# A change to a kernel

A Trainium2 kernel in raw Bass. Each change is traced through the code before it is run; then its result is given, and at the end why.

## The inputs

From the reference program:

~~~python
kernel_name = 'mk_conv_seq_d2_conv_nchw256_e588f0'
~~~

The reference program's inputs, by name, type and shape:

~~~text
x: float32 [8, 256, 128, 128]
L0_conv_pw1_w: float32 [256, 256]
L0_conv_pw1_b: float32 [256]
L0_conv_fc1_w: float32 [512, 256]
L0_conv_fc1_b: float32 [512]
L0_conv_fc2_w: float32 [256, 512]
L0_conv_fc2_b: float32 [256]
L0_conv_off_w: float32 [6, 256]
L0_conv_off_b: float32 [6]
L0_conv_dw3: float32 [256, 1, 3, 3]
L0_conv_dw5: float32 [256, 1, 5, 5]
L0_conv_dw7: float32 [256, 1, 7, 7]
L0_conv_pw_w: float32 [256, 768]
L0_conv_pw_b: float32 [256]
L1_conv_w_in: float32 [16, 256]
L1_conv_w_out: float32 [256, 16]
~~~

## The kernel

This version passes the check below. Parts that the changes do not touch are left out, as marked.

~~~python
from contextlib import ExitStack
import numpy as np
import concourse.bass as bass
from concourse import mybir
F32 = mybir.dt.float32
F16 = mybir.dt.float16
ALU = mybir.AluOpType
ACT = mybir.ActivationFunctionType
AX = mybir.AxisListType
P = 128
B, C = 8, 256
KH = C // P
PIX = P * P
ROWS = 4
CHUNK = ROWS * P
NCH = P // ROWS
XSLOTS = 4
PAD = 3
YP = P + 2 * PAD
TAP_ROWS = [(0, 3), (-1, 3), (1, 3), (-2, 2), (2, 2), (-3, 1), (3, 1)]
TSLOTS = sum(k for _, k in TAP_ROWS)
TCOLS = TSLOTS * P
PERIOD = 8
VCH = 4
NV = P // VCH
HID = 2 * C
M = 16
NBINS = 180
OUT3 = 3 * P
OHU = 16
NOH = P // OHU
PW_SCALE = 64.0
SATURATED = 16.63553
XQ = 3 * NCH
FD, FA = 38, 3
LP, LA, LD = 30, 18, 75
def build(nc, t):
    with ExitStack() as ctx:
        def sb(name, shape, dt=F32):
            return ctx.enter_context(nc.sbuf_tensor(name, shape, dt))
        def sem(name):
            return ctx.enter_context(nc.semaphore(name))
        names = ["w1T", "b1col", "fc1b", "fc2bB", "offT", "offbB", "pwT", "pwb", "winT",
                 "dft_fwd", "dft_c", "dft_s", "dft_ns", "inv_cs", "inv_nsc", "inv_c", "inv_ns",
                 "ident", "lower", "theta", "gain_lo", "gain_d", "high16", "band", "istap", "binrow", "centers"]
        k = {}
        for name in names:
            src = t[name]
            k[name] = sb("k_" + name, list(src.shape), F16 if name == "band" else F32)
        b1h = sb("b1h", [1, CHUNK], F16)
        b1l = sb("b1l", [1, CHUNK], F16)
        ones16 = sb("ones16", [P, P], F16)
        ones = sb("ones", [P, P])
        wo16 = sb("wo16", [3 * M, C], F16)
        wol = sb("wol", [3 * M, C], F16)
        zeros16 = sb("zeros16", [1, NBINS], F16)
        arena = sb("arena", [P, 2 * P * YP], F16)
        hT = [arena[:, i * P * YP:(i + 1) * P * YP].rearrange("p (c y) -> p c y", y=YP) for i in range(2)]
        work2 = sb("work2", [P, 2 * 2 * TCOLS + 4 * OUT3 * 2], F16)
        toep = [[work2[:, (2 * u + h) * TCOLS:(2 * u + h + 1) * TCOLS] for h in range(2)] for u in range(2)]
        gst0 = 4 * TCOLS
        gst = [work2[:, gst0 + 2 * OUT3 * s:gst0 + 2 * OUT3 * (s + 1)].bitcast(F32) for s in range(4)]
        MP = M * P
        f1 = work2[:, 0:4 * MP].bitcast(F32).rearrange("p (m c) -> p m c", m=M)
        mag_a = work2[:, 0:2 * MP].bitcast(F32)
        mag_b = work2[:, 2 * MP:4 * MP].bitcast(F32)
        gn = work2[:, 0:8 * P].bitcast(F32).rearrange("p (i u) -> p i u", i=4)
        bins = work2[0:1, 4 * MP:4 * MP + 14 * (NBINS + 2)].bitcast(F32).rearrange("p (i b) -> p i b", i=7)
        b1row = work2[0:1, 0:2 * CHUNK].bitcast(F32)
        woT = work2[0:3 * M, 2 * CHUNK:2 * CHUNK + 2 * C].bitcast(F32)
        G = ROWS * OUT3
        work3 = sb("work3", [P, 8 * G], F16)
        gl = [work3[:, 2 * G * g:2 * G * (g + 1)].bitcast(F32) for g in range(2)]
        gh = [work3[:, 4 * G + G * g:4 * G + G * (g + 1)] for g in range(2)]
        glo = [work3[:, 6 * G + G * g:6 * G + G * (g + 1)] for g in range(2)]
        f2 = work3[:, 0:4 * MP].bitcast(F32).rearrange("p (r m u) -> p r m u", r=2, m=M)
        FC = 2 * KH * HID
        fc1T = work3[:, 4 * MP:4 * MP + FC].bitcast(F32).rearrange("p (h o) -> p h o", h=KH)
        fc2T = work3[:, 4 * MP + FC:4 * MP + 2 * FC].bitcast(F32).rearrange("p (h o) -> p h o", h=HID // P)
        at = [0]
        def temp(*shape):
            size = int(np.prod(shape))
            a = work3[:, at[0]:at[0] + 2 * size].bitcast(F32)
            at[0] += 2 * size
            return a.rearrange("p (a b) -> p a b", a=shape[0]) if len(shape) == 2 else a
        hidb, g2b, pwm = temp(HID // P, P), temp(KH, P), temp(3, C)
        z, zm, gt, eq, zd = temp(C), temp(C), temp(C), temp(C), temp(P)
        assert at[0] <= 4 * MP
        work4 = sb("work4", [P, 2 * MP], F16)
        xproj = work4[:, :].bitcast(F32).rearrange("p (m y) -> p m y", m=M)
        enh_hl = work4[:, :].rearrange("p (t m x) -> p t m x", t=2, m=M)
        onehot = [sb(f"onehot{i}", [P, OHU, NBINS], F16) for i in range(2)]
        enh_in = [sb(f"enh_in{i}", [3 * M, 2 * CHUNK], F16) for i in range(2)]
        vbase = [sb(f"vbase{i}", [P, VCH, TSLOTS, PERIOD]) for i in range(2)]
        vsum = sb("vsum", [P, VCH, TSLOTS, PERIOD])
        vhl = [[sb(f"v{'hl'[h]}{i}", [P, VCH, TSLOTS, PERIOD], F16) for h in range(2)] for i in range(2)]
        xr = [sb(f"xr{s}", [P, KH, CHUNK]) for s in range(XSLOTS)]
        yst = [sb(f"yst{s}", [P, KH, CHUNK]) for s in range(2)]
        relu_out = sb("relu_out", [P, 2, CHUNK], F16)
# ... lines 100 to 117 left out
        R = sb("R", [P, TSLOTS])
# ... lines 119 to 130 left out
        ps = [ctx.enter_context(nc.psum_tensor(f"ps{i}", [P, 512], F32)) for i in range(8)]
        g_dram = nc.dram_tensor("conv_out", [P, P, OUT3], F32, kind="Internal").ap()
        y_dram = nc.dram_tensor("block_out", [KH, P, PIX], F32, kind="Internal").ap()
        e_dram = nc.dram_tensor("enhanced", [2 * M, P, P], F16, kind="Internal").ap()
        x_in_d, out_d = t["x"], t["out"]
        consts_in = sem("consts_in")
        setup = sem("setup")
        x_in = [sem(f"x_in{s}") for s in range(XSLOTS)]
        x_used = sem("x_used")
        ha_ready, ha_out = sem("ha_ready"), sem("ha_out")
        hb_ready, hi_done, lo_done = sem("hb_ready"), sem("hi_done"), sem("lo_done")
        fc_pe, fc_act, fc_dve = sem("fc_pe"), sem("fc_act"), sem("fc_dve")
        v_in = [sem(f"v_in{i}") for i in range(2)]
        v_step = sem("v_step")
        t_ready = sem("t_ready")
        conv_ready, conv_out = sem("conv_ready"), sem("conv_out")
        g_out = [sem(f"g_out{s}") for s in range(4)]
        g_in = [sem(f"g_in{s}") for s in range(2)]
        gh_done, glo_done = sem("gh_done"), sem("glo_done")
        xb_done, pw_ready = sem("xb_done"), sem("pw_ready")
        y_out = [sem(f"y_out{s}") for s in range(2)]
        xp_ready, xp_out = sem("xp_ready"), sem("xp_out")
        oh_in = [sem(f"oh_in{i}") for i in range(2)]
        ms_done, hist_done = sem("ms_done"), sem("hist_done")
        fcw_in = sem("fcw_in")
        l_pe, l_act, l_dve = sem("l_pe"), sem("l_act"), sem("l_dve")
        e_out, e_in = sem("e_out"), [sem(f"e_in{i}") for i in range(2)]
        mix_ready, mix_out = sem("mix_ready"), sem("mix_out")
        passed = {e: sem("passed_" + e) for e in ("sp", "pool", "dve", "pe")}
        SETUP = 13
        CX, C2, CV = XSLOTS, 2, 2 * VCH
        XI = 16 * XQ // XSLOTS
        XI1 = 16 * NCH // XSLOTS
        YI = 16 * NCH
        J4 = NCH // 4
        VS = 3 * NV
        block = ctx.enter_context(nc.Block())
        @block.sync
        def _(sp):
            for name in names:
                sp.dma_start(k[name][:], t[name]).then_inc(consts_in, 16)
            sp.dma_start(b1row, t["b1row"]).then_inc(consts_in, 16)
            sp.dma_start(woT, t["woT"]).then_inc(consts_in, 16)
            def load_x(n, phase, j, s):
                sp.wait_ge(x_used, n * XQ + j * 4 + (phase * NCH + 1 + s))
                src = x_in_d[bass.ds(n, 1), :, :, bass.ds((j * 4 + s) * CHUNK, CHUNK)].rearrange("n h p x -> p (n h) x")
                sp.dma_start(xr[s][:], src).then_inc(x_in[s], 16)
            def phase_a(n, onehots):
                sp.wait_ge(pw_ready, n * NCH + C2)
                sp.sem_inc(passed["sp"], 1)
                sp.dma_start(fc1T, t["fc1T"]).then_inc(fcw_in, 16)
                sp.dma_start(fc2T, t["fc2T"]).then_inc(fcw_in, 16)
                with sp.Fori(0, J4 // 2) as jj:
                    for i in range(2):
                        if onehots:
                            load_onehot(n, jj, i)
                        for s in range(XSLOTS):
                            sp.wait_ge(hb_ready, n * NCH + jj * 8 + (4 * i + s + 1))
                            sp.sem_inc(passed["sp"], 1)
                            load_x(n, 0, jj * 2 + i, s)
                sp.wait_ge(hb_ready, n * NCH + (NCH + CX))
                sp.wait_ge(x_used, n * XQ + (CX + NCH))
                sp.sem_inc(passed["sp"], 1)
            def load_onehot(n, jj, i):
                sp.wait_ge(hist_done, (n - 1) * NOH + jj * 2 + (i + 1))
                sp.sem_inc(passed["sp"], 1)
                sp.dma_start(onehot[i][:], t["onehot"][:, bass.ds((jj * 2 + i) * OHU, OHU), :]).then_inc(oh_in[i], 16)
            def load_enhanced(j, i):
                px = bass.ds((j * 4 + 2 * i) * CHUNK, 2 * CHUNK)
                sp.dma_start(enh_in[i][0:2 * M, :], e_flat[:, px]).then_inc(e_in[i], 16)
                sp.dma_start(enh_in[i][2 * M:3 * M, :], e_flat[0:M, px]).then_inc(e_in[i], 16)
            def load_y(n, j, s):
                sp.wait_ge(x_used, n * XQ + j * 4 + (NCH + 1 + s))
                sp.sem_inc(passed["sp"], 1)
                sp.dma_start(xr[s][:], y_dram[:, :, bass.ds((j * 4 + s) * CHUNK, CHUNK)].rearrange("h p x -> p h x"))\
                    .then_inc(x_in[s], 16)
            def store_out(n, j, s):
                sp.wait_ge(x_used, n * XQ + j * 4 + (NCH + CX + 1 + s))
                sp.sem_inc(passed["sp"], 1)
                sp.dma_start(out_d[bass.ds(n - 1, 1), :, :, bass.ds((j * 4 + s) * CHUNK, CHUNK)]
                             .rearrange("n h p x -> p (n h) x"), yst[s % 2][:]).then_inc(y_out[s % 2], 16)
            def start_mix(n):
                for i in range(2):
                    sp.wait_ge(y_out[i], (n - 1) * YI + (YI // 2 + 16))
                    sp.sem_inc(passed["sp"], 1)
                for s in range(4):
                    load_y(n, 0, s)
                sp.wait_ge(l_dve, (n - 1) * LD + LD)
                sp.wait_ge(l_act, (n - 1) * LA + LA)
                sp.sem_inc(passed["sp"], 1)
                sp.dma_start(e_dram.rearrange("m y x -> y m x"), enh_hl.rearrange("p t m x -> p (t m) x"))\
                    .then_inc(e_out, 16)
                sp.wait_ge(e_out, (n - 1) * 16 + 16)
                sp.sem_inc(passed["sp"], 1)
                for i in range(2):
                    load_enhanced(0, i)
            def mix_group(n, j, s, more):
                store_out(n, j, s)
                if more:
                    load_y(n, j + 1, s)
                    if s % 2:
                        sp.wait_ge(mix_ready, (n - 1) * NCH + j * 4 + (s + 1))
                        sp.sem_inc(passed["sp"], 1)
                        load_enhanced(j + 1, s // 2)
            def conv_group(n, j, g):
                for s in range(4):
                    sp.wait_ge(conv_out, n * P + j * 16 + (4 * g + s + 1 + C2))
                    sp.dma_start(g_dram[bass.ds(j * 16 + (4 * g + s), 1)].rearrange("c y f -> (c y) f"), gst[s])\
                        .then_inc(g_out[s], 16)
            def phase_c(n, mix):
                if mix:
                    start_mix(n)
                with sp.Fori(0, J4 - 1) as j:
                    for g in range(4):
                        conv_group(n, j, g)
                        if mix:
                            mix_group(n, j, g, True)
                for g in range(4):
                    conv_group(n, J4 - 1, g)
                    if mix:
                        mix_group(n, J4 - 1, g, False)
            def phase_d(n):
                for s in range(4):
                    sp.wait_ge(g_out[s], n * (16 * P // 4) + 16 * (P // 4 + 1))
                sp.wait_ge(x_used, n * XQ + (CX + 2 * NCH))
                sp.sem_inc(passed["sp"], 1)
                def load_d(j, s):
                    sp.wait_ge(glo_done, n * NCH + j * 4 + (s + 1))
                    sp.sem_inc(passed["sp"], 1)
                    sp.dma_start(gl[s % 2].rearrange("p (y f) -> p y f", y=ROWS),
                                 g_dram[:, bass.ds((j * 4 + s) * ROWS, ROWS), :]).then_inc(g_in[s % 2], 16)
                    load_x(n, 2, j, s)
                def store_y(j, s):
                    sp.wait_ge(x_used, n * XQ + j * 4 + (s + 1 + 2 * NCH + CX))
                    sp.sem_inc(passed["sp"], 1)
                    sp.dma_start(y_dram[:, :, bass.ds((j * 4 + s) * CHUNK, CHUNK)].rearrange("h p x -> p h x"),
                                 yst[s % 2][:]).then_inc(y_out[s % 2], 16)
                load_d(0, 0)
                load_d(0, 1)
                with sp.Fori(0, J4 - 1) as j:
                    for s in range(4):
                        load_d(j + (s + 2) // 4, (s + 2) % 4)
                        store_y(j, s)
                for s in range(4):
                    if s < 2:
                        load_d(J4 - 1, s + 2)
                    store_y(J4 - 1, s)
            e_flat = e_dram.rearrange("m y x -> m (y x)")
            phase_a(0, False)
            for s in range(XSLOTS):
                sp.sem_inc(x_in[s], XI1)
            phase_c(0, False)
            phase_d(0)
            with sp.Fori(1, B) as n:
                phase_a(n, True)
                phase_c(n, True)
                phase_d(n)
            with sp.Fori(0, NOH // 2) as jj:
                for i in range(2):
                    load_onehot(B, jj, i)
            for s in range(XSLOTS):
                sp.sem_inc(x_in[s], XI1)
            start_mix(B)
            with sp.Fori(0, J4 - 1) as j:
                for g in range(4):
                    mix_group(B, j, g, True)
            for g in range(4):
                mix_group(B, J4 - 1, g, False)
            for s in range(2):
                sp.wait_ge(y_out[s], 16 + B * YI)
        @block.gpsimd
        def _(pool):
            PL = nc.gpsimd
            pool.sem_inc(glo_done, C2)
            pool.sem_inc(v_step, 1)
            for h in range(2):
                PL.memset(hT[h][:, :, 0:PAD], 0.0).then_inc(setup, 1)
                PL.memset(hT[h][:, :, PAD + P:YP], 0.0).then_inc(setup, 1)
            def split_taps(n, c, i):
                step = n * VS + c * 6 + 3 * i
                pool.wait_ge(v_step, step + 1)
                pool.sem_inc(passed["pool"], 1)
                pool.dma_start(vbase[i][:], t["taps"][:, bass.ds((c * 2 + i) * VCH, VCH), :, :]).then_inc(v_in[i], 16)
                pool.wait_ge(v_in[i], n * (16 * NV // 2) + c * 16 + 16)
                PL.tensor_tensor(vsum[:], vbase[i][:], shifts[:].unsqueeze(1).to_broadcast([P, VCH, TSLOTS, PERIOD]),
                                 ALU.add).then_inc(v_step, 1)
                pool.wait_ge(t_ready, n * P + c * (2 * VCH) + (i * VCH + CV - VCH))
                pool.wait_ge(v_step, step + 2)
                pool.sem_inc(passed["pool"], 1)
                PL.tensor_copy(vhl[i][0][:], vsum[:]).then_inc(v_step, 1)
                pool.wait_ge(v_step, step + 3)
                PL.tensor_tensor(vhl[i][1][:], vsum[:], vhl[i][0][:], ALU.subtract).then_inc(v_step, 1)
            def add_block(n, j, s):
                pool.wait_ge(mix_out, (n - 1) * NCH + j * 4 + (s + 1 + C2))
                pool.wait_ge(x_in[s], n * XI + j * 16 + (XI1 + 16))
                PL.tensor_tensor(yst[s % 2][:], yst[s % 2][:], xr[s][:], ALU.add).then_inc(x_used, 1)
            def phase_c(n, mix):
                pool.wait_ge(fc_dve, n * FD + 32)
                pool.sem_inc(passed["pool"], 1)
                split_taps(n, 0, 0)
                split_taps(n, 0, 1)
                with pool.Fori(0, J4 - 1) as j:
                    for i in range(2):
                        split_taps(n, j * 2 + (i + 1), 0)
                        split_taps(n, j * 2 + (i + 1), 1)
                        if mix:
                            add_block(n, j, 2 * i)
                            add_block(n, j, 2 * i + 1)
                split_taps(n, NV // 2 - 1, 0)
                split_taps(n, NV // 2 - 1, 1)
                if mix:
                    for s in range(4):
                        add_block(n, J4 - 1, s)
            def phase_d(n):
                with pool.Fori(0, J4) as j:
                    for s in range(4):
                        pool.wait_ge(gh_done, n * NCH + j * 4 + (s + 1))
                        PL.tensor_tensor(glo[s % 2], gl[s % 2], gh[s % 2], ALU.subtract).then_inc(glo_done, 1)
            phase_c(0, False)
            phase_d(0)
            with pool.Fori(1, B) as n:
                phase_c(n, True)
                phase_d(n)
            with pool.Fori(0, J4) as j:
                for s in range(4):
                    add_block(B, j, s)
        @block.scalar
        def _(act):
            S = nc.scalar
            for s in range(4):
                act.sem_inc(g_out[s], 16)
            for s in range(2):
                act.sem_inc(y_out[s], 16)
            act.sem_inc(ha_out, C2)
            act.sem_inc(conv_out, C2)
            act.sem_inc(mix_out, C2)
            act.wait_ge(consts_in, 16 * (len(names) + 2))
            S.copy(b1h[:, :], b1row).then_inc(setup, 1)
            S.copy(wo16[:, :], woT).then_inc(setup, 1)
            act.wait_ge(setup, SETUP)
            def flat(ap):
                return ap.rearrange("p m c -> p (m c)")
            def phase_a(n):
                with act.Fori(0, NCH // 2) as j:
                    for s in range(2):
                        act.wait_ge(ha_ready, n * NCH + j * 2 + (s + 1))
                        act.wait_ge(ha_out, n * NCH + j * 2 + (s + 1))
                        S.activation(relu_out[:, s, :], ps[s][:, :], ACT.Relu, bias=k["b1col"][:, 1:2],
                                     accum_out=relu_hi[:, bass.ds(j * 2 + s, 1)]).then_inc(ha_out, 1)
                        act.wait_ge(hb_ready, n * NCH + j * 2 + (s + 1 + CX))
                        S.activation(
                            hT[0][:, :, bass.ds((j * 2 + s) * ROWS + PAD, ROWS)].rearrange("p c y -> p y c"),
                            ps[2 + s][:, :].rearrange("p (y c) -> p y c", y=ROWS), ACT.Relu).then_inc(hi_done, 1)
            def phase_b(n):
                act.wait_ge(fc_dve, n * FD + 25)
                S.activation(offt[:, :], off[:, :], ACT.Tanh).then_inc(fc_act, 1)
                act.wait_ge(fc_act, n * FA + 1)
                S.activation(th[:, 0:3], offt[:, 0:3], ACT.Tanh, scale=0.5).then_inc(fc_act, 1)
                S.activation(th[:, 3:6], offt[:, 3:6], ACT.Tanh).then_inc(fc_act, 1)
            def mix_group(n, j, g):
                act.wait_ge(mix_ready, (n - 1) * NCH + j * 4 + (g + 1))
                act.wait_ge(y_out[g % 2], (n - 1) * YI + j * 32 + (YI // 2 + 16 * (g // 2 + 1)))
                for h in range(KH):
                    ins = S.copy(yst[g % 2][:, h, :], ps[4 + 2 * (g % 2) + h][:, :])
                ins.then_inc(mix_out, 1)
            def phase_c(n, mix):
                with act.Fori(0, J4) as j:
                    for g in range(4):
                        for s in range(4):
                            act.wait_ge(conv_ready, n * P + j * 16 + (4 * g + s + 1 + C2))
                            act.wait_ge(g_out[s], n * (16 * P // 4) + j * 64 + 16 * (g + 1))
                            S.copy(gst[s], ps[s % 2][:, 0:OUT3]).then_inc(conv_out, 1)
                        if mix:
                            mix_group(n, j, g)
            def phase_d(n):
                with act.Fori(0, J4) as j:
                    for s in range(4):
                        g = s % 2
                        act.wait_ge(g_in[g], n * (16 * NCH // 2) + j * 32 + 16 * (s // 2 + 1))
                        act.wait_ge(pw_ready, n * NCH + j * 4 + (s + 1))
                        S.copy(gh[g], gl[g]).then_inc(gh_done, 1)
                        act.wait_ge(x_in[s], n * XI + j * 16 + (2 * XI1 + 16))
                        for h in range(KH):
                            S.activation(xr[s][:, h, :], xr[s][:, h, :], ACT.Identity,
                                         bias=k["pwb"][:, h:h + 1]).then_inc(xb_done, 1)
            def phase_e1(n):
                for g in range(0, 8, 2):
                    act.wait_ge(l_pe, n * LP + (g + 1))
                    S.copy(flat(f1[:, 2 * g:2 * g + 2, :]), ps[g % 4][:, :]).then_inc(l_act, 1)
                for g in range(4):
                    act.wait_ge(l_pe, n * LP + (9 + 2 * g))
                    S.copy(flat(f2[:, 0, 4 * g:4 * g + 4, :]), ps[4 + g % 2][:, :]).then_inc(l_act, 1)
                act.wait_ge(l_act, n * LA + 8)
                act.wait_ge(l_pe, n * LP + 16)
                S.activation(mag_a, flat(f2[:, 0, :, :]), ACT.Square).then_inc(l_act, 1)
                act.wait_ge(l_dve, n * LD + 10)
                S.activation(mag_b, mag_a, ACT.Sqrt).then_inc(l_act, 1)
            def phase_e2(n):
                for g in range(0, 8, 2):
                    act.wait_ge(l_pe, n * LP + (19 + g))
                    S.copy(flat(f1[:, 2 * g:2 * g + 2, :]), ps[g % 4][:, :]).then_inc(l_act, 1)
                for g in range(4):
                    act.wait_ge(l_pe, n * LP + (27 + g))
                    S.copy(flat(enh_hl[:, 0, 4 * g:4 * g + 4, :]), ps[4 + g % 3][:, :]).then_inc(l_act, 1)
            phase_a(0)
            phase_b(0)
            phase_c(0, False)
            phase_d(0)
            phase_e1(0)
            with act.Fori(1, B) as n:
                phase_a(n)
                phase_e2(n - 1)
                phase_b(n)
                phase_c(n, True)
                phase_d(n)
                phase_e1(n)
# ... lines 447 to 451 left out
        def _(dve):
            V = nc.vector
            dve.sem_inc(x_used, CX)
            dve.sem_inc(lo_done, C2)
            dve.sem_inc(t_ready, CV)
            dve.sem_inc(xp_out, C2)
            V.memset(ones[:, :], 1.0).then_inc(setup, 1)
            V.memset(ones16[:, :], 1.0).then_inc(setup, 1)
# ... lines 460 to 466 left out
            def flat(ap):
                return ap.rearrange("p m c -> p (m c)")
            def histogram_piece(n, jj, i):
                piece = magm[:, bass.ds((jj * 2 + i) * OHU, OHU)]
                dve.wait_ge(hist_done, n * NOH + jj * 2 + (i + 1))
                V.tensor_copy(ms[i][:, :, 0], piece).then_inc(ms_done, 1)
                dve.wait_ge(ms_done, n * (2 * NOH) + jj * 4 + (2 * i + 1))
                V.tensor_tensor(ms[i][:, :, 1], piece, ms[i][:, :, 0], ALU.subtract).then_inc(ms_done, 1)
# ... lines 475 to 491 left out
            def phase_b(n):
                steps = [0]
                def fc(ins):
                    steps[0] += 1
                    ins.then_inc(fc_dve, 1)
                    dve.wait_ge(fc_dve, n * FD + steps[0])
                def fc_products(i):
                    dve.wait_ge(fc_pe, n * 6 + i)
                dve.wait_ge(x_used, n * XQ + (CX + NCH))
                fc(V.tensor_reduce(xsum[:, :], xs[:, :, :], AX.X, ALU.add))
                dve.wait_ge(ha_out, n * NCH + (NCH + C2))
                fc(V.tensor_reduce(g2[:, 1:2], relu_hi[:, :], AX.X, ALU.add))
                fc_products(2)
# ... lines 505 to 536 left out
                for q, rows_q in (3, 3), (2, 2), (1, 2):
                    fc(V.tensor_copy(R[:, at:at + rows_q * q].rearrange("p (a q) -> p a q", q=q),
                                     rq[:, 0:q].unsqueeze(1).to_broadcast([P, rows_q, q])))
                    at += rows_q * q
                fc(V.tensor_tensor(shifts[:], R[:, :].unsqueeze(2).to_broadcast([P, TSLOTS, PERIOD]), k["istap"][:], ALU.mult))
                fc(V.tensor_scalar(sc[:, :], s1p[:, :], mask[:, 0:1], PW_SCALE, ALU.mult, ALU.mult))
                for q in range(3):
                    fc(V.tensor_scalar(pwm[:, q, :], k["pwT"][:, q, :], sc[:, q:q + 1], None, ALU.mult))
                fc(V.tensor_copy(pwh[:, :, :], pwm))
                fc(V.tensor_tensor(pwl[:, :, :], pwm, pwh[:, :, :], ALU.subtract))
                assert steps[0] == FD, steps
            def phase_c(n):
                dve.sem_inc(passed["dve"], 1)
                with dve.Fori(0, NV // 2) as c:
                    for i in range(2):
                        dve.wait_ge(v_step, n * VS + c * 6 + (3 * i + 4))
                        for ci in range(VCH):
                            u = ci % 2
                            dve.wait_ge(conv_ready, n * P + c * (2 * VCH) + (i * VCH + ci + 1))
                            for h in range(2):
                                ins = V.tensor_tensor(
                                    toep[u][h].rearrange("p (t a r) -> p t a r", t=TSLOTS, r=PERIOD),
                                    vhl[i][h][:, ci, :, :].unsqueeze(2).to_broadcast([P, TSLOTS, P // PERIOD, PERIOD]),
                                    k["band"][:].rearrange("p (a r) -> p a r", r=PERIOD).unsqueeze(1)
                                    .to_broadcast([P, TSLOTS, P // PERIOD, PERIOD]), ALU.mult)
                            ins.then_inc(t_ready, 1)
            def phase_d(n):
                def block_sum(j, s):
                    g = s % 2
                    dve.wait_ge(pw_ready, n * NCH + j * 4 + (s + 1 + C2))
                    dve.wait_ge(xb_done, n * (KH * NCH) + j * 8 + KH * (s + 1))
                    dve.wait_ge(y_out[g], n * YI + j * 32 + 16 * (s // 2 + 1))
                    dve.wait_ge(xp_ready, n * NCH + j * 4 + (s + 1))
                    for h in range(KH):
                        ins = V.scalar_tensor_tensor(out=yst[g][:, h, :], in0=ps[2 * g + h][:, :], scalar=1.0 / PW_SCALE,
                                                     in1=xr[s][:, h, :], op0=ALU.mult, op1=ALU.add)
                    ins.then_inc(x_used, 1)
                def project_out(j, s):
                    dve.wait_ge(xp_ready, n * NCH + j * 4 + (s + 1 + C2))
                    V.tensor_copy(xproj[:, :, bass.ds((j * 4 + s) * ROWS, ROWS)].rearrange("p m y -> p y m"),
                                  ps[4 + s % 2][:, 0:ROWS * M].rearrange("p (y m) -> p y m", y=ROWS)).then_inc(xp_out, 1)
                block_sum(0, 0)
                with dve.Fori(0, J4 - 1) as j:
                    for s in range(4):
                        block_sum(j + (s + 1) // 4, (s + 1) % 4)
                        project_out(j, s)
                for s in range(4):
                    if s < 3:
                        block_sum(J4 - 1, s + 1)
                    project_out(J4 - 1, s)
            done = [0]
            def st(n, ins):
                done[0] += 1
                ins.then_inc(l_dve, 1)
            def link(n, ins):
                st(n, ins)
                dve.wait_ge(l_dve, n * LD + done[0])
# ... lines 594 to 607 left out
            def phase_e2(n):
                done[0] = 12
                def ln(ins):
                    link(n, ins)
                dve.wait_ge(hist_done, n * NOH + (NOH + C2))
                ln(V.tensor_copy(h2[:, :], ps[4][0:2, 0:NBINS]))
                dve.wait_ge(l_pe, n * LP + 17)
                ln(V.tensor_copy(hp[:, 1:NBINS + 1], ps[5][0:1, 0:NBINS]))
                N = NBINS
# ... lines 617 to 620 left out
                BIG = 1.0e30
# ... lines 622 to 677 left out
                assert done[0] == LD, done
            phase_a(0, False)
            dve.wait_ge(x_used, CX + NCH)
            dve.sem_inc(x_used, NCH)
            phase_b(0)
# ... lines 683 to 685 left out
            with dve.Fori(1, B) as n:
                phase_a(n, True)
                phase_e2(n - 1)
                phase_b(n)
                phase_c(n)
                phase_d(n)
                phase_e1(n)
            with dve.Fori(0, NOH // 2) as jj:
                for i in range(2):
                    histogram_piece(B - 1, jj, i)
            dve.sem_inc(x_used, NCH)
            phase_e2(B - 1)
        @block.tensor
        def _(pe):
            T = nc.tensor
            pe.sem_inc(hb_ready, CX)
            pe.sem_inc(conv_ready, C2)
            pe.sem_inc(pw_ready, C2)
            pe.sem_inc(xp_ready, C2)
            pe.sem_inc(hist_done, C2)
            pe.wait_ge(setup, SETUP)
            def histogram_piece(n, jj, i):
                pe.wait_ge(ms_done, n * (2 * NOH) + jj * 4 + 2 * (i + 1))
                pe.wait_ge(oh_in[i], n * (16 * NOH // 2) + jj * 16 + 16)
                for u in range(OHU):
                    mm = T.matmul(ps[4][0:2, 0:NBINS], ms[i][:, u, :], onehot[i][:, u, :], start=False, stop=False,
                                  skip_group_check=True)
                mm.then_inc(hist_done, 1)
            def start_histogram():
                pe.sem_inc(passed["pe"], 1)
                T.matmul(ps[4][0:2, 0:NBINS], ones16[0:1, 0:2], zeros16[:, :], start=True, stop=False, skip_group_check=True)
            def phase_a(n, histogram):
                if histogram:
                    pe.wait_ge(ms_done, (n - 1) * (2 * NOH) + 2)
                    start_histogram()
                with pe.Fori(0, J4 // 2) as jj:
                    for i in range(2):
                        for s in range(4):
# ... lines 724 to 731 left out
                            for part in (b1h, b1l):
                                T.matmul(ps[2 + g][:, :], ones16[0:1, :], part[:, :], start=(part is b1h), stop=False,
                                         skip_group_check=True)
                            for r in range(ROWS):
                                for h in range(KH):
                                    mm = T.matmul(ps[2 + g][:, r * P:(r + 1) * P], xr[s][:, h, r * P:(r + 1) * P],
                                                  k["w1T"][:, h, 0:P], start=False, stop=(r == ROWS - 1 and h == KH - 1),
                                                  skip_group_check=True)
                            mm.then_inc(hb_ready, 1)
                        if histogram:
                            histogram_piece(n - 1, jj, i)
            def pixel_sums(chunk, first, last):
                for h in range(2):
                    mm = T.matmul(ps[7][0:1, :], ones16[:, 0:1], hT[h][:, :, bass.ds(chunk * ROWS + PAD, ROWS)],
                                  start=(first and h == 0), stop=(last and h == 1), skip_group_check=True)
                return mm
            def phase_b1(n):
                pe.wait_ge(lo_done, n * NCH + (NCH + C2))
                pe.sem_inc(passed["pe"], 1)
                pixel_sums(0, True, False)
                with pe.Fori(1, NCH - 1) as c:
                    pixel_sums(c, False, False)
                pixel_sums(NCH - 1, False, True).then_inc(fc_pe, 1)
            def phase_b2(n):
                pe.wait_ge(fcw_in, n * 32 + 32)
# ... lines 757 to 772 left out
                pe.wait_ge(fc_dve, n * FD + 20)
                T.matmul(ps[5][:, 6:7], s1row[:, :], ones[0:1, 0:1], start=True, stop=True).then_inc(fc_pe, 1)
                pe.wait_ge(fc_dve, n * FD + 24)
                for h in range(KH):
                    mm = T.matmul(ps[5][:, 8:14], g2b[:, h, :], k["offT"][:, h, :], start=(h == 0), stop=(h == KH - 1))
                mm.then_inc(fc_pe, 1)
            def mix_group(n, j, g):
                i = g // 2
                pe.wait_ge(e_in[i], (n - 1) * (32 * J4) + j * 32 + 32)
                pe.wait_ge(mix_out, (n - 1) * NCH + j * 4 + (g + 1))
                for h in range(KH):
                    mm = T.matmul(ps[4 + 2 * (g % 2) + h][:, :], wol[:, h * P:(h + 1) * P],
                                  enh_in[i][:, (g % 2) * CHUNK:(g % 2 + 1) * CHUNK], start=True, stop=True)
                mm.then_inc(mix_ready, 1)
            def phase_c(n, mix):
                with pe.Fori(0, J4) as j:
                    for c in range(16):
                        u = c % 2
                        pe.wait_ge(t_ready, n * P + j * 16 + (c + 1 + CV))
                        pe.wait_ge(conv_out, n * P + j * 16 + (c + 1))
                        col = 0
                        for i, (dy, q) in enumerate(TAP_ROWS):
                            for hd, hw in ((0, 0), (0, 1), (1, 0)):
                                mm = T.matmul(ps[u][:, 0:q * P],
                                              hT[hd][:, bass.ds(j * 16 + c, 1), PAD + dy:PAD + dy + P].rearrange("p c y -> p (c y)"),
                                              toep[u][hw][:, col:col + q * P],
                                              start=(i == 0 and hd + hw == 0), stop=(i == len(TAP_ROWS) - 1 and hd == 1),
                                              skip_group_check=True)
                            col += q * P
                        mm.then_inc(conv_ready, 1)
                        if mix and c % 4 == 3:
                            mix_group(n, j, c // 4)
            def phase_d(n):
                def pointwise(j, s):
                    g = s % 2
                    pe.wait_ge(glo_done, n * NCH + j * 4 + (s + 1 + C2))
                    pe.wait_ge(x_used, n * XQ + j * 4 + (s + CX + 2 * NCH - 1))
                    parts = [a.rearrange("p (y q x) -> p q y x", y=ROWS, q=3) for a in (gh[g], glo[g])]
                    for h in range(KH):
                        for i, (w, d) in enumerate(((pwh, 0), (pwl, 0), (pwh, 1))):
                            for q in range(3):
                                mm = T.matmul(ps[2 * g + h][:, :], w[:, q, h * P:(h + 1) * P], parts[d][:, q, :, :],
                                              start=(i == 0 and q == 0), stop=(i == 2 and q == 2))
                    mm.then_inc(pw_ready, 1)
                def project(j, s):
                    g = s % 2
                    pe.wait_ge(x_used, n * XQ + j * 4 + (s + 1 + CX + 2 * NCH))
                    pe.wait_ge(xp_out, n * NCH + j * 4 + (s + 1))
                    for r in range(ROWS):
                        for h in range(KH):
                            mm = T.matmul(ps[4 + g][:, r * M:(r + 1) * M], yst[g][:, h, r * P:(r + 1) * P], k["winT"][:, h, :],
                                          start=(h == 0), stop=(h == KH - 1))
                    mm.then_inc(xp_ready, 1)
                pe.wait_ge(fc_dve, n * FD + FD)
                pointwise(0, 0)
                with pe.Fori(0, J4 - 1) as j:
                    for s in range(4):
                        pointwise(j + (s + 1) // 4, (s + 1) % 4)
                        project(j, s)
                for s in range(4):
                    if s < 3:
                        pointwise(J4 - 1, s + 1)
                    project(J4 - 1, s)
            def phase_e1(n):
                pe.wait_ge(xp_out, n * NCH + (NCH + C2))
                for g in range(8):
                    if g >= 4:
                        pe.wait_ge(l_dve if g % 2 else l_act, n * (LD if g % 2 else LA) + ((g - 4) // 2 + 1))
                    for i in range(2):
                        mm = T.matmul(ps[g % 4][:, i * 2 * P:(i + 1) * 2 * P], xproj[:, 2 * g + i, :], k["dft_fwd"][:],
                                      start=True, stop=True)
                    mm.then_inc(l_pe, 1)
                pe.wait_ge(l_act, n * LA + 4)
                pe.wait_ge(l_dve, n * LD + 4)
                for g in range(4):
                    re, im = (f1[:, 4 * g:4 * g + 4, r * P:(r + 1) * P] for r in range(2))
                    if g >= 2:
                        pe.wait_ge(l_act, n * LA + (5 + g - 2))
                    T.matmul(ps[4 + g % 2][:, :], k["dft_c"][:], re, start=True, stop=False)
                    T.matmul(ps[4 + g % 2][:, :], k["dft_s"][:], im, start=False, stop=True).then_inc(l_pe, 1)
                    if g >= 2:
                        pe.wait_ge(l_dve, n * LD + (5 + g - 2))
                    T.matmul(ps[6 + g % 2][:, :], k["dft_c"][:], im, start=True, stop=False)
                    T.matmul(ps[6 + g % 2][:, :], k["dft_ns"][:], re, start=False, stop=True).then_inc(l_pe, 1)
            def phase_e2(n):
                pe.wait_ge(l_dve, n * LD + 51)
                pe.sem_inc(passed["pe"], 1)
                T.matmul(ps[6][:, 0:2], ones[0:1, :], pc[:, 8:10], start=True, stop=True).then_inc(l_pe, 1)
                pe.wait_ge(l_dve, n * LD + 67)
                for g in range(8):
                    if g >= 4:
                        pe.wait_ge(l_dve if g % 2 else l_act, n * (LD if g % 2 else LA) + ((68 if g % 2 else 11) + (g - 4) // 2))
                    for i in range(2):
                        m = 2 * g + i
                        T.matmul(ps[g % 4][:, i * 2 * P:(i + 1) * 2 * P], f2[:, 0, m, :], k["inv_cs"][:], start=True, stop=False)
                        mm = T.matmul(ps[g % 4][:, i * 2 * P:(i + 1) * 2 * P], f2[:, 1, m, :], k["inv_nsc"][:], start=False, stop=True)
                    mm.then_inc(l_pe, 1)
                pe.wait_ge(l_act, n * LA + 14)
                pe.wait_ge(l_dve, n * LD + 71)
                for g in range(4):
                    if g == 3:
                        pe.wait_ge(l_dve, n * LD + 72)
                    for i in range(4):
                        m = 4 * g + i
                        T.matmul(ps[4 + g % 3][:, i * P:(i + 1) * P], f1[:, m, 0:P], k["inv_c"][:], start=True, stop=False)
                        mm = T.matmul(ps[4 + g % 3][:, i * P:(i + 1) * P], f1[:, m, P:2 * P], k["inv_ns"][:], start=False, stop=True)
                    mm.then_inc(l_pe, 1)
            def histogram_sum(n):
                pe.wait_ge(l_dve, n * LD + 13)
                pe.sem_inc(passed["pe"], 1)
                T.matmul(ps[5][0:1, 0:NBINS], ones[0:2, 0:1], h2[:, :], start=True, stop=True).then_inc(l_pe, 1)
            phase_a(0, False)
            phase_b1(0)
# ... lines 886 to 915 left out
    step = (np.arange(NBINS, dtype=f) / f(NBINS)).astype(f)
# ... lines 917 to 927 left out
def tables():
    g = np.arange(P)
    a = 2 * np.pi * np.outer(g, g) / P
    c, s = np.cos(a), np.sin(a)
    out = {"dft_fwd": np.concatenate([c, -s], 1) / P, "dft_c": c, "dft_s": s, "dft_ns": -s,
           "inv_cs": np.concatenate([c, s], 1), "inv_nsc": np.concatenate([-s, c], 1), "inv_c": c / P, "inv_ns": -s / P,
           "ident": np.eye(P), "lower": (np.arange(C)[None, :] < g[:, None])}
    out = {name: np.ascontiguousarray(v, dtype=np.float32) for name, v in out.items()}
    out["band"] = (np.abs(g[:, None] - g[None, :]) <= PAD).astype(np.float16)
    out["istap"] = tap_rows([np.ones((P, 1, size, size), np.float32) for size in (7, 5, 3)])[:, 0]
    out.update(geometry())
    return out
def halves(a):
    return np.ascontiguousarray(np.swapaxes(a.reshape((-1, P) + a.shape[1:]), 0, 1))
def tap_rows(dws):
    padded = []
    for dw in dws:
        size = dw.shape[-1]
        full = np.zeros((P, 2 * PAD + 1, PERIOD), np.float32)
        m = PAD - size // 2
        full[:, m:m + size, m:m + size] = dw[:P, 0]
        padded.append(full)
    rows = np.stack([padded[q][:, PAD + dy] for dy, kinds in TAP_ROWS for q in range(kinds)], 1)
    index = (np.arange(P)[:, None] - np.arange(PERIOD)[None, :] + PAD) % PERIOD
    return np.ascontiguousarray(np.moveaxis(rows[:, :, index], 2, 0))
def kernel(**inputs):
# ... lines 954 to 959 left out
    arrays = {
        "x": a["x"].reshape(B, KH, P, PIX),
        "w1T": halves(a[L0 + "pw1_w"].T), "b1col": halves(a[L0 + "pw1_b"]),
        "b1row": np.tile(a[L0 + "pw1_b"][:P], ROWS)[None],
        "fc1T": halves(a[L0 + "fc1_w"].T), "fc1b": halves(a[L0 + "fc1_b"]),
        "fc2T": halves(a[L0 + "fc2_w"].T), "fc2bB": np.tile(a[L0 + "fc2_b"][None], (P, 1)),
        "offT": halves(a[L0 + "off_w"][order].T), "offbB": np.tile(a[L0 + "off_b"][order][None], (P, 1)),
        "pwT": np.transpose(pw, (2, 1, 0)), "pwb": halves(a[L0 + "pw_b"]),
        "winT": halves(a["L1_conv_w_in"].T), "woT": np.tile(a["L1_conv_w_out"].T, (3, 1)),
# ... lines 969 to 973 left out
    t = {name: nc.dram_tensor("in_" + name, v.shape, mybir.dt.from_np(v.dtype), kind="ExternalInput").ap()
         for name, v in arrays.items()}
    t["out"] = nc.dram_tensor("out", (B, KH, P, PIX), F32, kind="ExternalOutput").ap()
# ... lines 977 to 980 left out
~~~

## The check

Each version is built for the chip and then run in the instruction-level simulator with its race detector on. The run must end, and the outputs must be finite and agree with the reference within bounds. A version can fail by a data race, a semaphore race, a deadlock, NaN or inf, wrong values, a read of memory that it has not written, or a refusal by the build. The simulator fills memory that was never written with NaN and refuses most reads of bytes that still belong to an earlier tile.

## Change 1, to the kernel above

~~~diff
--- before.py
+++ after.py
@@ -22,6 +22,7 @@
 TCOLS = TSLOTS * P
 PERIOD = 8
 VCH = 4
+CR = 4
 NV = P // VCH
 HID = 2 * C
 M = 16
@@ -57,7 +58,6 @@
         arena = sb("arena", [P, 2 * P * YP], F16)
         hT = [arena[:, i * P * YP:(i + 1) * P * YP].rearrange("p (c y) -> p c y", y=YP) for i in range(2)]
         work2 = sb("work2", [P, 2 * 2 * TCOLS + 4 * OUT3 * 2], F16)
-        toep = [[work2[:, (2 * u + h) * TCOLS:(2 * u + h + 1) * TCOLS] for h in range(2)] for u in range(2)]
         gst0 = 4 * TCOLS
         gst = [work2[:, gst0 + 2 * OUT3 * s:gst0 + 2 * OUT3 * (s + 1)].bitcast(F32) for s in range(4)]
         MP = M * P
@@ -74,6 +74,8 @@
         gh = [work3[:, 4 * G + G * g:4 * G + G * (g + 1)] for g in range(2)]
         glo = [work3[:, 6 * G + G * g:6 * G + G * (g + 1)] for g in range(2)]
         f2 = work3[:, 0:4 * MP].bitcast(F32).rearrange("p (r m u) -> p r m u", r=2, m=M)
+        toep = [[(work2, work3)[u // 2][:, (2 * (u % 2) + h) * TCOLS:(2 * (u % 2) + h + 1) * TCOLS] for h in range(2)]
+                for u in range(CR)]
         FC = 2 * KH * HID
         fc1T = work3[:, 4 * MP:4 * MP + FC].bitcast(F32).rearrange("p (h o) -> p h o", h=KH)
         fc2T = work3[:, 4 * MP + FC:4 * MP + 2 * FC].bitcast(F32).rearrange("p (h o) -> p h o", h=HID // P)
@@ -158,7 +160,7 @@
         mix_ready, mix_out = sem("mix_ready"), sem("mix_out")
         passed = {e: sem("passed_" + e) for e in ("sp", "pool", "dve", "pe")}
         SETUP = 13
-        CX, C2, CV = XSLOTS, 2, 2 * VCH
+        CX, C2, CV, CS = XSLOTS, 2, 2 * VCH, 6
         XI = 16 * XQ // XSLOTS
         XI1 = 16 * NCH // XSLOTS
         YI = 16 * NCH
@@ -234,7 +236,7 @@
                         load_enhanced(j + 1, s // 2)
             def conv_group(n, j, g):
                 for s in range(4):
-                    sp.wait_ge(conv_out, n * P + j * 16 + (4 * g + s + 1 + C2))
+                    sp.wait_ge(conv_out, n * P + j * 16 + (4 * g + s + 1 + CR))
                     sp.dma_start(g_dram[bass.ds(j * 16 + (4 * g + s), 1)].rearrange("c y f -> (c y) f"), gst[s])\
                         .then_inc(g_out[s], 16)
             def phase_c(n, mix):
@@ -302,29 +304,35 @@
         def _(pool):
             PL = nc.gpsimd
             pool.sem_inc(glo_done, C2)
-            pool.sem_inc(v_step, 1)
+            pool.sem_inc(v_step, CS)
             for h in range(2):
                 PL.memset(hT[h][:, :, 0:PAD], 0.0).then_inc(setup, 1)
                 PL.memset(hT[h][:, :, PAD + P:YP], 0.0).then_inc(setup, 1)
-            def split_taps(n, c, i):
-                step = n * VS + c * 6 + 3 * i
-                pool.wait_ge(v_step, step + 1)
+            def load_taps(n, c, i):
+                pool.wait_ge(v_step, n * VS + c * 6 + (3 * i + 1))
                 pool.sem_inc(passed["pool"], 1)
                 pool.dma_start(vbase[i][:], t["taps"][:, bass.ds((c * 2 + i) * VCH, VCH), :, :]).then_inc(v_in[i], 16)
+            def split_taps(n, c, i, more=True):
+                step = n * VS + c * 6 + 3 * i
+                if more:
+                    load_taps(n, c + i, 1 - i)
                 pool.wait_ge(v_in[i], n * (16 * NV // 2) + c * 16 + 16)
+                pool.wait_ge(v_step, step + CS)
+                pool.sem_inc(passed["pool"], 1)
                 PL.tensor_tensor(vsum[:], vbase[i][:], shifts[:].unsqueeze(1).to_broadcast([P, VCH, TSLOTS, PERIOD]),
                                  ALU.add).then_inc(v_step, 1)
                 pool.wait_ge(t_ready, n * P + c * (2 * VCH) + (i * VCH + CV - VCH))
-                pool.wait_ge(v_step, step + 2)
+                pool.wait_ge(v_step, step + CS + 1)
                 pool.sem_inc(passed["pool"], 1)
                 PL.tensor_copy(vhl[i][0][:], vsum[:]).then_inc(v_step, 1)
-                pool.wait_ge(v_step, step + 3)
+                pool.wait_ge(v_step, step + CS + 2)
                 PL.tensor_tensor(vhl[i][1][:], vsum[:], vhl[i][0][:], ALU.subtract).then_inc(v_step, 1)
             def add_block(n, j, s):
                 pool.wait_ge(mix_out, (n - 1) * NCH + j * 4 + (s + 1 + C2))
                 pool.wait_ge(x_in[s], n * XI + j * 16 + (XI1 + 16))
                 PL.tensor_tensor(yst[s % 2][:], yst[s % 2][:], xr[s][:], ALU.add).then_inc(x_used, 1)
             def phase_c(n, mix):
+                load_taps(n, 0, 0)
                 pool.wait_ge(fc_dve, n * FD + 32)
                 pool.sem_inc(passed["pool"], 1)
                 split_taps(n, 0, 0)
@@ -337,7 +345,7 @@
                             add_block(n, j, 2 * i)
                             add_block(n, j, 2 * i + 1)
                 split_taps(n, NV // 2 - 1, 0)
-                split_taps(n, NV // 2 - 1, 1)
+                split_taps(n, NV // 2 - 1, 1, more=False)
                 if mix:
                     for s in range(4):
                         add_block(n, J4 - 1, s)
@@ -362,7 +370,7 @@
             for s in range(2):
                 act.sem_inc(y_out[s], 16)
             act.sem_inc(ha_out, C2)
-            act.sem_inc(conv_out, C2)
+            act.sem_inc(conv_out, CR)
             act.sem_inc(mix_out, C2)
             act.wait_ge(consts_in, 16 * (len(names) + 2))
             S.copy(b1h[:, :], b1row).then_inc(setup, 1)
@@ -397,9 +405,9 @@
                 with act.Fori(0, J4) as j:
                     for g in range(4):
                         for s in range(4):
-                            act.wait_ge(conv_ready, n * P + j * 16 + (4 * g + s + 1 + C2))
+                            act.wait_ge(conv_ready, n * P + j * 16 + (4 * g + s + 1 + CR))
                             act.wait_ge(g_out[s], n * (16 * P // 4) + j * 64 + 16 * (g + 1))
-                            S.copy(gst[s], ps[s % 2][:, 0:OUT3]).then_inc(conv_out, 1)
+                            S.copy(gst[s], ps[s][:, 0:OUT3]).then_inc(conv_out, 1)
                         if mix:
                             mix_group(n, j, g)
             def phase_d(n):
@@ -549,9 +557,9 @@
                 dve.sem_inc(passed["dve"], 1)
                 with dve.Fori(0, NV // 2) as c:
                     for i in range(2):
-                        dve.wait_ge(v_step, n * VS + c * 6 + (3 * i + 4))
+                        dve.wait_ge(v_step, n * VS + c * 6 + (3 * i + CS + 3))
                         for ci in range(VCH):
-                            u = ci % 2
+                            u = ci % CR
                             dve.wait_ge(conv_ready, n * P + c * (2 * VCH) + (i * VCH + ci + 1))
                             for h in range(2):
                                 ins = V.tensor_tensor(
@@ -699,7 +707,7 @@
         def _(pe):
             T = nc.tensor
             pe.sem_inc(hb_ready, CX)
-            pe.sem_inc(conv_ready, C2)
+            pe.sem_inc(conv_ready, CR)
             pe.sem_inc(pw_ready, C2)
             pe.sem_inc(xp_ready, C2)
             pe.sem_inc(hist_done, C2)
@@ -787,7 +795,7 @@
             def phase_c(n, mix):
                 with pe.Fori(0, J4) as j:
                     for c in range(16):
-                        u = c % 2
+                        u = c % CR
                         pe.wait_ge(t_ready, n * P + j * 16 + (c + 1 + CV))
                         pe.wait_ge(conv_out, n * P + j * 16 + (c + 1))
                         col = 0
~~~

### Trace

1. The diff, in order.
- `CR = 4`: new ring depth.
- `toep` grows from two slots in `work2` to four, slots 2 and 3 in `work3`.
- `CS = 6`: new credit for `v_step`.
- `conv_group` (SP): the `conv_out` offset becomes CR.
- Pool: `v_step` starts at CS; the `vbase` DMA becomes `load_taps`, issued one group ahead; the `v_step` waits move; the last group has `more=False`.
- ACT: `conv_out` credit CR, `conv_ready` offset CR, copy source `ps[s]`.
- DVE: `v_step` wait offset `CS + 3`, `u = ci % CR`.
- PE: `conv_ready` credit CR, `u = c % CR`, so banks ps[0] to ps[3].

2. Geometry of the new slots. TSLOTS = 3+3+3+2+2+1+1 = 15, and TCOLS = 1920 fp16 columns. Slots 0 and 1 take work2[0:7680], as before, with `gst0` = 7680. Slot 2 takes work3[0:3840], slot 3 work3[3840:7680]. G = 4·384 = 1536, so `work3` has 12288 columns and both slots lie inside it. No allocation grows. Both `work2` and `work3` exist when the list is now built.

3. What else lives in work3[0:7680]?
- The temps: hidb 0:1024, g2b 1024:1536, pwm 1536:3072, z/zm/gt/eq 3072:5120, zd 5120:5376.
- f2: 0:8192.
- gl[0] 0:3072, gl[1] 3072:6144, gh[0] 6144:7680.
- fc1T starts at 8192 and fc2T at 10240, so neither overlaps the slots.

4. Can DVE's first write of slot 2 in phase_c(n) hit a live temp? The last user of `pwm` is `fc(V.tensor_tensor(pwl...` , and `fc` waits on `fc_dve` after each instruction, so it has completed. PE reads `g2b` for `ps[5][:, 8:14]` and increments `fc_pe`. The consumer of that result lies in the omitted part of phase_b; the ACT Tanh of `off` waits for `fc_dve` 25, and the taps depend on it, so the dependency has to pass through DVE before step 32. The `hidb` reads are earlier on PE. Matmuls start and complete in program order, by the Trainium skill's TensorE page, so the later `fc_pe` covers them.

5. Is f2 of image n-1 still read? PE reads it in phase_e2 while writing ps[g%4]. The following matmuls wait for `l_act` 14 and `l_dve` 71, and DVE's phase_e2 finishes at LD = 75 with reads of the later PE products. DVE runs phase_b(n) and phase_c(n) after that. Columns 5376 to 7680, which phase_b never wrote, are covered by the same chain. The middle of phase_e2 is left out, but its printed counts force it.

6. At the other end, can SP's load of gl[0] land while PE reads slot 2? `phase_d` waits on every `g_out[s]` for n·512 + 16·33, which is the 16 credit plus all 32 stores. The last store, chunk 127, waited on `conv_out` ≥ 128n+128+CR; that ACT copy waited on `conv_ready` ≥ 128n+128+CR; that increment sits on PE's last matmul. All toeplitz reads precede the first gl load. gh[0] is written only after `g_in`, later still.

7. Toeplitz ring by hand. DVE chunk d waits `conv_ready` ≥ 128n + d + 1.
- n=0, d=0..3: 1 to 4, met by the credit 4.
- d=4 needs 5: chunk 0 done, same slot 0.
- d=66 needs 67: 63 real, so chunk 62, slot 2.
- d=127 needs 128: 124 real, so chunk 123, slot 3.
- n=1, d=2 needs 131, already met by 132 after image 0; slot 2 has had other users since, ordered in steps 4 and 5.

The slot of DVE is `ci % 4`; the chunk is 8c+4i+ci, so it agrees with PE's `c % CR`. PE waits `t_ready` ≥ d+1+8 with credit 8, so its own chunk is written.

8. PSUM ring. PE chunk c waits `conv_out` ≥ c+1 with credit 4: c=3 passes at once, c=4 needs 5, meaning ACT's copy of chunk 0 out of ps[0]. c=127 needs 128, so chunk 123 from ps[3] is copied. ACT waits `conv_ready` ≥ chunk+1+4 and reads ps[s], where chunk%4 = s. SP waits `conv_out` ≥ chunk+1+4 before storing gst[s]. All three offsets match the credits, and the `g_out` guard on `gst` is unchanged.

9. Are ps[2] and ps[3] free when conv first writes them? ACT reads ps[2+s] in phase_a under `hi_done`. PE's phase_b1 waits `lo_done` for all 32 chunks; the DVE body that posts it is left out, but computing the low half needs the hT high half. phase_e2's readers of ps[2] (ACT) and ps[3] (DVE) are waited for by `l_act` 14 and `l_dve` 71. Any DVE reader in phase_b precedes the first `t_ready`, which PE awaits. Mix uses banks 4 to 7, disjoint from the four conv banks, so a whole-bank clear by `start=True` harms nothing.

10. Conv to phase_d on ps[2], ps[3]: pointwise(0,1) waits `glo_done`, reached through ACT copy, SP store, `g_out`, gl load, `gh_done`, Pool subtract. ACT's final ps[3] read is ordered.

11. Pool credits. Let k = 2c+i; A, B, C are the three increments of group k. Real count is v_step − 6.
- A(k) waits 96n+3k+6: C(k-1) done, so `vsum` is free.
- B waits 3k+7: A done. C waits 3k+8: B done.
- DVE waits 3k+9: C(k) done, so both vhl halves are ready.
- load(k) waits 3k+1: real 3k−5 = 3(k−2)+1, exactly A(k−2), the last reader of `vbase[k%2]`.

k=0 needs 1 and k=1 needs 4, both met by 6; k=2 needs 7, A(0). For image 1, load(0) needs 97: real 91, A(30) of image 0.

12. Load coverage. split(c,0) loads (c,1); split(c,1) loads (c+1,0). Prologue loads (0,0). In the loop j runs to 6, whose last split is c=14, i=1, loading (15,0). split(15,0) loads (15,1), and `more=False` stops there. Each of 32 groups is loaded once, in bounds. `v_in[i]` waits n·256+16c+16: 16 loads per image per semaphore. Could two loads be in flight on one `v_in[i]`? load(k+2) needs A(k), which waited for load(k), so only one is.

13. The load now precedes the `fc_dve` wait of 32. It touches only `taps` and `vbase`, while A(0), the reader of `shifts`, still follows the wait; shifts is step 32 of FD = 38. The `vhl` guard needs `t_ready` ≥ 4k+4, real 4(k−1), so groups through k−2 are consumed; it still precedes B and C.

14. Could the prefetch block? load(k+1) inside split(k) waits for A(k−1), already issued on Pool before it, with no dependence on group k. The deeper rings only loosen PE and DVE waits; the order of mix groups and stores is untouched. No cycle. `v_step` has one incrementing engine, each increment chained by a wait, so no wait can be met by a different one.

15. Operands: TensorE reads fp16 SBUF slices, DVE writes fp16 SBUF from two SBUF inputs starting at partition 0, and ACT reads fp32 PSUM into fp32 SBUF. All are legal.

16. Weighing: no fault is found. The riskiest new access is slots 2 and 3 in `work3`, shared with f2, the temps and gl; phase_d's `sp.wait_ge(g_out[s], ...)` closes the far end, and the per-step `fc_dve` waits, together with the `fc_pe` increments of step 4 and the phase_e2 chain of step 5, close the near end. The remaining doubt is the omitted lines of phases a, b and e2. The forecast is that the version passes.

Verdict before the run: it passes the check (chance of passing: 91 in 100).

### Result

The version passed the check.

## Why change 1 passed

A near version deadlocked:

~~~text
DeadlockException: Deadlock detected!
simulate(): machine quiescent with 5 timeline(s) still parked — deadlock:
  Core 0: PL waits for an instruction of its own.
  The program has branches, so an instruction said to be still to come may never run.
  Core 0: PL is stuck at I-1626 (EventSemaphore, just before kernel.py:314): v_step (Sem117) is 1 and must be >= 4. PL I-1629 (TensorTensor, kernel.py:320) would add 1, but comes 3 instructions after this wait, on the same engine; 47 more instructions would add to it.
[cut]
~~~

From that version to this one:

~~~diff
--- before.py
+++ after.py
@@ -161,5 +161,5 @@
         passed = {e: sem("passed_" + e) for e in ("sp", "pool", "dve", "pe")}
         SETUP = 13
-        CX, C2, CV = XSLOTS, 2, 2 * VCH
+        CX, C2, CV, CS = XSLOTS, 2, 2 * VCH, 6
         XI = 16 * XQ // XSLOTS
         XI1 = 16 * NCH // XSLOTS
@@ -305,5 +305,5 @@
             PL = nc.gpsimd
             pool.sem_inc(glo_done, C2)
-            pool.sem_inc(v_step, 1)
+            pool.sem_inc(v_step, CS)
             for h in range(2):
                 PL.memset(hT[h][:, :, 0:PAD], 0.0).then_inc(setup, 1)
@@ -318,11 +318,13 @@
                     load_taps(n, c + i, 1 - i)
                 pool.wait_ge(v_in[i], n * (16 * NV // 2) + c * 16 + 16)
+                pool.wait_ge(v_step, step + CS)
+                pool.sem_inc(passed["pool"], 1)
                 PL.tensor_tensor(vsum[:], vbase[i][:], shifts[:].unsqueeze(1).to_broadcast([P, VCH, TSLOTS, PERIOD]),
                                  ALU.add).then_inc(v_step, 1)
                 pool.wait_ge(t_ready, n * P + c * (2 * VCH) + (i * VCH + CV - VCH))
-                pool.wait_ge(v_step, step + 2)
+                pool.wait_ge(v_step, step + CS + 1)
                 pool.sem_inc(passed["pool"], 1)
                 PL.tensor_copy(vhl[i][0][:], vsum[:]).then_inc(v_step, 1)
-                pool.wait_ge(v_step, step + 3)
+                pool.wait_ge(v_step, step + CS + 2)
                 PL.tensor_tensor(vhl[i][1][:], vsum[:], vhl[i][0][:], ALU.subtract).then_inc(v_step, 1)
             def add_block(n, j, s):
@@ -556,5 +558,5 @@
                 with dve.Fori(0, NV // 2) as c:
                     for i in range(2):
-                        dve.wait_ge(v_step, n * VS + c * 6 + (3 * i + 4))
+                        dve.wait_ge(v_step, n * VS + c * 6 + (3 * i + CS + 3))
                         for ci in range(VCH):
                             u = ci % CR
~~~

The version holds because the credit on `v_step` matches a tap load issued one group ahead. With k = 2c+i, `load_taps` waits for 96n+3k+1. `pool.sem_inc(v_step, CS)` gives 6, so only 96n+3k−5 real increments are needed. That is the add of group k−2, the last reader of `vbase[k % 2]`. Group 1's load needs 4 and finds 6; group 2's needs 7, the first add.

The near version kept `pool.sem_inc(v_step, 1)` while already loading ahead. Inside the first `split_taps`, the load for group 1 then needed 3 real increments, which come from group 0's three instructions, placed after it on Pool. The message shows this: `v_step` "is 1 and must be >= 4", and I-1629 "comes 3 instructions after this wait, on the same engine".

The larger credit alone would have left the other waits too weak. The new `pool.wait_ge(v_step, step + CS)`, `step + CS + 1`, `step + CS + 2` and DVE's `3 * i + CS + 3` keep the real counts at 3k, 3k+1, 3k+2 and 3k+3. So `vsum` and the `vhl` halves stay ordered. The rule comes from the code and the message: an in-order engine must not wait for an increment that it issues only after that wait.

The trace in hindsight. The forecast was right. Steps 11 and 14 decided it: step 11 gives 3k−5 real increments for a load, and step 14 shows that the load inside group k needs only group k−1's add, already issued. Step 16 ranked the `work3` slots as riskier, while the near version failed at the credit; both places had been traced.

Steps 4, 5 and 9 rested partly on left-out lines: the middle of `phase_b`, `phase_e2`, and the `lo_done` increments. The passing run, with the race detector on, settles those doubts for the simulator only: slots 2 and 3 against `f2` and the temps, and `ps[2]` and `ps[3]` at the start of the convolution. On a chip this is not run.

To carry over. When a load is moved one group ahead on an in-order engine, recount its semaphore wait as real increments and check that all of them that the same engine issues are issued before the wait. When the credit is raised for this, shift every other wait on that semaphore by the same amount, unless it is meant to loosen.
